# A change to a kernel

A Trainium2 kernel in raw Bass. Each change is traced through the code before it is run; then its result is given, and at the end why.

## The inputs

The reference program's inputs, by name, type and shape:

~~~text
x: float32 [16, 256, 256]
ctx_1024: float32 [16, 256, 256]
mask_BxS2_bf1: bool [16, 256]
mask_BxS2_bk0: bool [16, 256]
L0_xattn_w_q: float32 [256, 256]
L0_xattn_w_k: float32 [256, 64]
L0_xattn_w_v: float32 [256, 64]
L0_xattn_w_out: float32 [256, 256]
L0_ffn_dw_kernel: float32 [256, 1, 3]
L0_ffn_dw_bias: float32 [256]
L0_ffn_pw_w: float32 [256, 256]
L0_ffn_pw_b: float32 [256]
L0_ffn_router_w: float32 [8, 256]
L0_ffn_router_b: float32 [8]
L0_ffn_expert_w: float32 [8, 256, 256]
L0_ffn_expert_b: float32 [8, 256]
L0_ffn_out_w: float32 [256, 256]
L0_ffn_out_b: float32 [256]
L0_ffn_norm_w: float32 [256]
L0_ffn_ff_down_w: float32 [64, 256]
L0_ffn_ff_down_b: float32 [64]
L0_ffn_ff_up_w: float32 [256, 64]
L0_ffn_ff_up_b: float32 [256]
~~~

## The kernel

This version passes the check below. Parts that the changes do not touch are left out, as marked.

~~~python
import math
import numpy as np
import concourse.bass as bass
from concourse import mybir
from contextlib import ExitStack
F32 = mybir.dt.float32
F32R = mybir.dt.float32r
BF16 = mybir.dt.bfloat16
U32 = mybir.dt.uint32
U8 = mybir.dt.uint8
ALU = mybir.AluOpType
ACT = mybir.ActivationFunctionType
AX = mybir.AxisListType
B, T, D = 16, 256, 256
NH, NG, DH = 16, 4, 16
R = NH // NG
P = 128
NT, NK = T // P, D // P
NE, TOPK = 8, 2
HID = D // 4
HALF = DH // 2
LN_EPS, RMS_EPS = 1e-5, 1e-6
Q_TERMS = (0, 0, 1, 1, 0, 2)
K_TERMS = (0, 1, 0, 1, 2, 0)
MASK_ROW = len(Q_TERMS) * DH
MAX_ROW = MASK_ROW + 1
S_ROWS = MASK_ROW + 1
MAX_TERMS = 2
ST_ROWS = MAX_ROW + MAX_TERMS
MASKED = -float(2.0 ** 100)
W_SIZES = (("q", NK * D), ("out", NK * D), ("pw", NK * D), ("router", NK * NE), ("moe_out", NK * D),
# ... lines 32 to 36 left out
W_COLS = _at
EARLY = W_AT["q"][1]
MIDDLE = W_AT["experts"][0]
B_EXPERTS, B_MOE_OUT, B_UP, B_ROUTER = 0, NE * D, NE * D + D, NE * D + 2 * D
B_COLS = B_ROUTER + NE
BC_EXPERTS, BC_MOE_OUT, BC_UP, BC_ROUTER = 0, NE * D // P, NE * D // P + D // P, NE * D // P + 2 * D // P
BC_COLS = BC_ROUTER + 1
POOL_CONSTS = 11
WORK_COLS = 2 * NG * 2 * T + 2 * 2 * T + 9 * NT * D + 8 * D + T
CHUNKS = 8
Q_DMAS, K_DMAS = 2 * len(Q_TERMS) + 1, len(K_TERMS) + 1
def rope_tables():
    theta = np.float32(10000.0) ** (-np.arange(0, DH, 2, dtype=np.float32) / np.float32(DH))
    angle = (np.arange(T, dtype=np.float32)[:, None] * theta[None, :].astype(np.float32)).astype(np.float32)
    cos, sin = np.cos(angle).astype(np.float32).T, np.sin(angle).astype(np.float32).T
    scale = np.float32(1.0 / math.sqrt(DH))
    cq, sq = np.repeat(cos, NH, axis=0) * scale, np.repeat(sin, NH, axis=0) * scale
    ck, sk = np.repeat(cos, NG, axis=0), np.repeat(sin, NG, axis=0)
    q = np.stack([cq, cq, sq, -sq], axis=1)
    k = np.stack([np.concatenate([ck, ck]), np.concatenate([sk, -sk])], axis=1)
    return np.ascontiguousarray(q.astype(np.float32)), np.ascontiguousarray(k.astype(np.float32))
def build(nc, a, out):
    ctx = ExitStack()
    def sb(name, shape, dt=F32):
        return ctx.enter_context(nc.sbuf_tensor(name, shape, dt))[:]
    def ps(name, shape, dt=F32):
        return ctx.enter_context(nc.psum_tensor(name, shape, dt))[:]
    def sem(name):
        return ctx.enter_context(nc.semaphore(name))
    with ctx:
        work = sb("work", [P, WORK_COLS])
        carved = [0]
        def carve(*dims):
            n = math.prod(dims)
            view = work[:, carved[0]:carved[0] + n]
            carved[0] += n
            if len(dims) == 1:
                return view
            names = "a b c".split()[:len(dims)]
            return view.rearrange(f"p ({' '.join(names)}) -> p {' '.join(names)}",
                                  **dict(zip(names[1:], dims[1:])))
# ... lines 78 to 95 left out
        pw_b = sb("pw_b", [P, NK])
# ... lines 97 to 111 left out
        key_dram = nc.dram_tensor("key_rows", (B, T), BF16).ap()
        alive_dram = nc.dram_tensor("alive_rows", (B, T), BF16).ap()
# ... lines 114 to 155 left out
        cv_lo = sb("cv_lo", [P, NK, T], F32R)
        sp_ = carve(NK, T)
        u = carve(NK, T)
        u_hi = sb("u_hi", [P, 2, NK, T], F32R)
# ... lines 160 to 165 left out
        top_w = sb("top_w", [P, TOPK, NT])
        hot = sb("hot", [P, NT, 2, NE])
        rw = sb("rw", [P, 2, NT, NE])
        ys = carve(4, 2, D)
        acc = carve(NT, D)
        sq = carve(NT, D)
        ssum = sb("ssum", [P, NT])
        ms3 = sb("ms3", [P, NT])
        rstd3 = sb("rstd3", [P, NT])
        h = carve(NT, D)
        hx = carve(NT, D)
        hT_hi = sb("hT_hi", [P, NK, T], F32R)
        hT_lo = sb("hT_lo", [P, NK, T], F32R)
        cT_hi, cT_lo = hT_hi, hT_lo
        gl = carve(T)
        gl_hi = sb("gl_hi", [P, T], F32R)
        gl_lo = sb("gl_lo", [P, T], F32R)
        y = carve(NT, D)
        sc = [ps(f"sc{n}", [P, 1024]) for n in range(2)]
        e_bank = [ps(f"e{n}", [P, 512]) for n in range(2)]
        g_bank = [ps(f"g{n}", [P, 512]) for n in range(2)]
        names = """w_in wx_in wq_in wk_in small_in mask_in bias_in rope_in pool_const id_ready w_hi_ready w_lo_ready wx_hi_ready wx_lo_ready early_hi early_lo
            const_ready ident_cast bias_zero bias_step bias_rows_in mask_step mask_ready any_mm alive_ready mask_rows_out
            x_in0 x_in1 ctx_in0 ctx_in1 ln1_stats ln1_mv ln1_ve ln1_pow ln1_rstd xn_ready xT_mm xT_hi_ready xT_lo_ready kv_mm q_mm
            rope_q_step rope_k_step q_ready k_ready v_ready t0_ready r1_ready t1_ready t2_ready q_stack_in k_stack_in
            s_mm max_ready m_step m_ready mT_mm mT_ready m_rows_in st_mm exp_ready pv_mm o0_ready o1_ready oT_mm rec_ready on_ready
            onT_mm onT_hi_ready onT_lo_ready att_mm xres_in x1_ready
            ln2_stats ln2_mv ln2_ve ln2_rstd ln2_neg ln2_shift xn2_ready x2T_mm z_ready tap_ready conv_step cv_hi_ready cv_lo_ready pw_mm sp_ready
            u_ready u_hi_ready u_lo_ready rt_mm topv_ready topi_ready topd_ready th_ready rw_step rw_ready
            ex_mm ys_ready comb_step cT_mm cT_hi_ready cT_lo_ready ow_mm sq_ready ms_ready rstd3_ready h_ready hx_ready
            hT_mm hT_hi_ready hT_lo_ready dn_mm gl_ready gl_hi_ready gl_lo_ready up_mm y_ready out_done dve_settled pool_settled""".split()
        S = {n: sem(n) for n in names}
        def wait(eng, name, value):
            if isinstance(value, int) and value <= 0:
                return
            eng.wait_ge(S[name], value)
        def settled(eng, name):
            eng.sem_inc(S[name], 1)
        def live(b):
            return not isinstance(b, int) or 0 <= b < B
        def pipeline(eng, body):
            for b in (-1, 0, 1, 2, 3):
                body(b, b % 2)
            with eng.Fori(4, B - 3, 2) as b:
                body(b, 0)
                body(b + 1, 1)
            for b in (B - 2, B - 1, B, B + 1, B + 2):
                body(b, b % 2)
        def w(part, which):
            lo, hi = W_AT[which]
            return part[:, lo:hi]
        def w_late_k(which):
            lo, hi = W_AT[which]
            return w_late[:, lo - EARLY:hi - EARLY].rearrange("p (k n) -> p k n", k=NK)
        def w_k(part, which):
            return w(part, which).rearrange("p (k n) -> p k n", k=NK)
# ... lines 222 to 224 left out
        def _(sp):
            def load(b, p):
                wait(sp, "xn_ready", 2 * (b - 1))
                sp.dma_start(xin[:, p], a["x_tok"][b]).then_inc(S[f"x_in{p}"], 16)
                wait(sp, "kv_mm", b - 1)
                sp.dma_start(ctxin[:, p], a["ctx_T"][b]).then_inc(S[f"ctx_in{p}"], 16)
# ... lines 231 to 248 left out
            sp.dma_start(bias_c[0:NE, BC_ROUTER:BC_COLS], a["b_router"].rearrange("(p c) -> p c", p=NE)).then_inc(S["bias_in"], 16)
            sp.dma_start(w_late_k("out"), a["w_out"]).then_inc(S["w_in"], 16)
            sp.dma_start(w_late_k("pw"), a["w_pw"]).then_inc(S["w_in"], 16)
            sp.dma_start(w_late_k("router"), a["w_router"]).then_inc(S["w_in"], 16)
            sp.dma_start(w_late_k("moe_out"), a["w_moe_out"]).then_inc(S["w_in"], 16)
            sp.dma_start(w_late_k("down")[:, :, 0:HID], a["w_down"]).then_inc(S["w_in"], 16)
            sp.dma_start(up_late[0:HID], a["w_up"]).then_inc(S["w_in"], 16)
            sp.dma_start(w_late_k("experts"), a["w_experts"]).then_inc(S["wx_in"], 16)
            sp.dma_start(conv_w, a["conv_w"]).then_inc(S["small_in"], 16)
            sp.dma_start(conv_b, a["conv_b"]).then_inc(S["small_in"], 16)
            sp.dma_start(pw_b, a["b_pw"]).then_inc(S["small_in"], 16)
            sp.dma_start(down_b[0:HID], a["b_down"]).then_inc(S["small_in"], 16)
            sp.dma_start(norm_w, a["norm_w"].partition_broadcast(P)).then_inc(S["small_in"], 16)
            sp.wait_ge(S["mask_rows_out"], 32)
            sp.wait_ge(S["const_ready"], 4)
            sp.wait_ge(S["pool_const"], POOL_CONSTS)
            def bias_stack():
                sp.wait_ge(S["bias_step"], 4)
                for n in range(3):
                    for row, col, parts, cols in ((B_EXPERTS, BC_EXPERTS, P, NE * D // P), (B_MOE_OUT, BC_MOE_OUT, P, D // P),
                                                  (B_UP, BC_UP, P, D // P), (B_ROUTER, BC_ROUTER, NE, 1)):
                        sp.dma_start(bias_rows[n:n + 1, row:row + parts * cols],
                                     bias_t[n][0:parts, col:col + cols]).then_inc(S["bias_rows_in"], 16)
            def body(b, p):
# ... lines 273 to 299 left out
                if live(b + 1):
# ... lines 301 to 304 left out
                    for at, t in enumerate(Q_TERMS):
                        for half in range(2):
                            if t == 2 and not (isinstance(n, int) and n == 0):
                                row = at * DH + half * HALF
                                sp.dma_start(q_stack[row:row + HALF, o], qk_t[t][:, half]).then_inc(S["q_stack_in"], 16)
                if isinstance(b, int) and b == -1:
                    bias_stack()
            pipeline(sp, body)
            sp.wait_ge(S["out_done"], 16 * B)
        @block.gpsimd
        def _(pool):
# ... lines 316 to 323 left out
            def const(ins, value):
                ins.then_inc(S["pool_const"], 1)
                pool.wait_ge(S["pool_const"], value)
            g.memset(bias_c, 0.0).then_inc(S["bias_zero"], 1)
            pool.wait_ge(S["bias_zero"], 1)
            const(g.memset(down_b[HID:P], 0.0), 2)
            const(g.memset(w_late_k("down")[:, :, HID:P], 0.0), 3)
            const(g.memset(up_late[HID:P], 0.0), 4)
            const(g.memset(v_aug, 0.0), 5)
# ... lines 333 to 336 left out
            def later_consts():
                const(g.memset(k_stack[MASK_ROW:ST_ROWS], 1.0), 9)
                const(g.memset(bias_rows, 0.0), 10)
                const(g.memset(z, 0.0), 11)
            def ln1_scale(n):
                wait(pool, "ln1_mv", 2 * n + 2)
                wait(pool, "xn_ready", 2 * n)
                settled(pool, "pool_settled")
                g.tensor_scalar(ve1, mv1[:, :, 1], LN_EPS, 1.0, ALU.add, ALU.mult).then_inc(S["ln1_ve"], 1)
                wait(pool, "ln1_ve", n + 1)
                g.tensor_tensor(pw1, ve1, minus_half, ALU.pow).then_inc(S["ln1_pow"], 1)
                if isinstance(n, int) and n == 0:
                    pool.wait_ge(S["alive_ready"], 1)
                wait(pool, "ln1_pow", n + 1)
                g.tensor_tensor(rstd1, pw1, alive_tok[:, bass.ds(n, 1)].rearrange("p o q -> p (o q)"),
                                ALU.mult).then_inc(S["ln1_rstd"], 1)
            def body(b, p):
                o = 1 - p
                Fr, M1, M2 = live(b + 1), live(b - 1), live(b - 2)
                m1, m2, n = b - 1, b - 2, b + 1
                if isinstance(b, int) and b == -1:
                    ln1_scale(0)
                    pool.wait_ge(S["ln1_rstd"], 1)
                    later_consts()
                if Fr:
                    wait(pool, "rope_k_step", 3 * n + 3)
                    wait(pool, "t0_ready", n)
                    wait(pool, "r1_ready", n)
                    if isinstance(b, int) and b == -1:
                        pool.wait_ge(S["const_ready"], 4)
                    g.tensor_tensor(qk[0:64, 2], rk1, rk2, ALU.add).then_inc(S["k_ready"], 1)
                    wait(pool, "rope_q_step", 3 * n + 3)
                    wait(pool, "k_ready", n + 1)
                    g.tensor_tensor(qk[:, 0:2], rq1, rq2, ALU.add).then_inc(S["q_ready"], 1)
                    wait(pool, "t0_ready", n + 1)
                    wait(pool, "t1_ready", n)
                    g.tensor_tensor(qk_r, qk, qk_t[0], ALU.subtract).then_inc(S["r1_ready"], 1)
                if M1:
                    wait(pool, "ln2_ve", m1 + 1)
                    wait(pool, "ln2_mv", 2 * m1 + 2)
                    wait(pool, "xn2_ready", 2 * m1)
                    settled(pool, "pool_settled")
                    g.tensor_scalar(neg2, mv2[:, :, 0], -1.0, None, ALU.mult).then_inc(S["ln2_neg"], 1)
                    g.tensor_tensor(rstd2, ve2, minus_half, ALU.pow).then_inc(S["ln2_rstd"], 1)
                    wait(pool, "ln2_neg", m1 + 1)
                    wait(pool, "ln2_rstd", m1 + 1)
                    g.tensor_tensor(shift2, neg2, rstd2, ALU.mult).then_inc(S["ln2_shift"], 1)
                if M1:
                    wait(pool, "cv_hi_ready", m1 + 1)
                    wait(pool, "pw_mm", m1)
                    g.tensor_tensor(cv_lo, cv, cv_hi.bitcast(F32), ALU.subtract).then_inc(S["cv_lo_ready"], 1)
                if M1:
                    wait(pool, "sp_ready", 2 * m1 + 2)
                    wait(pool, "u_hi_ready", m1)
                    wait(pool, "u_lo_ready", m1)
                    g.tensor_tensor(u, z[:, :, 2:T + 2], sp_, ALU.add).then_inc(S["u_ready"], 1)
                if Fr:
                    wait(pool, "t1_ready", n + 1)
                    wait(pool, "q_stack_in", 16 * Q_DMAS * n)
                    wait(pool, "k_stack_in", 16 * K_DMAS * n)
                    g.tensor_tensor(qk_t[2], qk_r, qk_t[1], ALU.subtract).then_inc(S["t2_ready"], 1)
                if M2:
                    wait(pool, "sq_ready", 2 * m2 + 2)
                    settled(pool, "pool_settled")
                    g.tensor_scalar(ms3, ssum, 1.0 / D, RMS_EPS, ALU.mult, ALU.add).then_inc(S["ms_ready"], 1)
                    wait(pool, "ms_ready", m2 + 1)
                    wait(pool, "h_ready", 2 * m2)
                    g.tensor_tensor(rstd3, ms3, minus_half, ALU.pow).then_inc(S["rstd3_ready"], 1)
                if live(b + 2):
                    ln1_scale(b + 2)
                if M1:
                    wait(pool, "topv_ready", 2 * m1 + 2)
                    g.tensor_tensor(top_d, top_v[:, :, 1], top_v[:, :, 0], ALU.subtract).then_inc(S["topd_ready"], 1)
                    wait(pool, "topi_ready", 2 * m1 + 2)
                    wait(pool, "rw_step", 7 * m1)
                    settled(pool, "pool_settled")
                    g.tensor_copy(top_f, top_i[:, :, 0:TOPK]).then_inc(S["rw_step"], 1)
                if M1:
                    wait(pool, "th_ready", m1 + 1)
                    settled(pool, "pool_settled")
                    g.tensor_scalar(top_w[:, 0], top_th, -0.5, 0.5, ALU.mult, ALU.add).then_inc(S["rw_step"], 1)
                    g.tensor_scalar(top_w[:, 1], top_th, 0.5, 0.5, ALU.mult, ALU.add).then_inc(S["rw_step"], 1)
                    wait(pool, "rw_step", 7 * m1 + 3)
                    wait(pool, "rw_ready", 2 * m1)
                    settled(pool, "pool_settled")
                    for q in range(NT):
                        for k in range(TOPK):
                            g.tensor_scalar(hot[:, q, k], iota8, top_f[:, q, k:k + 1], top_w[:, k, q:q + 1],
                                            ALU.is_equal, ALU.mult).then_inc(S["rw_step"], 1)
                    wait(pool, "rw_step", 7 * m1 + 7)
                    wait(pool, "comb_step", 16 * (m1 - 1))
                    for q in range(NT):
                        g.tensor_tensor(rw[:, o, q], hot[:, q, 0], hot[:, q, 1], ALU.add).then_inc(S["rw_ready"], 1)
                if M2:
                    wait(pool, "h_ready", 2 * m2 + 2)
                    wait(pool, "y_ready", m2)
                    g.tensor_tensor(hx, h, x1[:, p], ALU.add).then_inc(S["hx_ready"], 1)
                    wait(pool, "gl_hi_ready", m2 + 1)
                    wait(pool, "up_mm", m2)
# ... lines 436 to 438 left out
        def _(act):
# ... lines 440 to 445 left out
            def ys_chunk(b, e):
                m = b - 2
                wait(act, "ex_mm", CHUNKS * m + e + 1)
                wait(act, "comb_step", 16 * m + max(0, 4 * ((e - 4) // 2) + 4))
                s.activation(ys[:, e % 4].rearrange("p a d -> p (a d)"), e_bank[e % 2],
                             ACT.Silu).then_inc(S["ys_ready"], 1)
            def exp_chunk(b, c):
                r = c // 2
                wait(act, "st_mm", CHUNKS * b + c + 1)
                wait(act, "pv_mm", 4 * b + r - 1)
                s.activation(probs[:, r % 2, 2 * (c % 2):2 * (c % 2) + 2].rearrange("p g n -> p (g n)"), sc[c % 2],
                             ACT.Exp).then_inc(S["exp_ready"], 1)
            def copy(dst, src, done):
                s.activation(dst, src, ACT.Copy).then_inc(S[done], 1)
            def flat(x):
                return x.rearrange("p k n -> p (k n)")
            def first_hi(n):
                wait(act, "xT_mm", n + 1)
                wait(act, "q_mm", n)
                wait(act, "xT_lo_ready", n)
                copy(flat(xT_hi), g_bank[0], "xT_hi_ready")
            def body(b, p):
                o = 1 - p
                A, Fr, M1, M2 = live(b), live(b + 1), live(b - 1), live(b - 2)
                m1, m2, n = b - 1, b - 2, b + 1
                if isinstance(b, int) and b == -1:
                    first_hi(0)
                if M2:
                    act.preload_act_table(ACT.Silu)
                if M1:
                    wait(act, "onT_mm", m1 + 1)
                    wait(act, "att_mm", m1)
                    wait(act, "onT_lo_ready", m1)
                    copy(flat(onT_hi), g_bank[0], "onT_hi_ready")
                if Fr:
                    wait(act, "q_ready", n + 1)
# ... lines 482 to 495 left out
                if Fr:
                    wait(act, "r1_ready", n + 1)
                    wait(act, "t2_ready", n)
                    copy(flat(qk_t[1]), flat(qk_r), "t1_ready")
                    if isinstance(n, int) and n == 0:
                        for term, ready in ((1, "t1_ready"), (2, "t2_ready")):
                            wait(act, ready, 1)
# ... lines 503 to 508 left out
                if M2:
                    ys_chunk(b, 2)
                if M1:
                    wait(act, "ln2_shift", m1 + 1)
                    wait(act, "x1_ready", m1 + 1)
                    wait(act, "x2T_mm", m1)
                    for q in range(NT):
                        s.activation(xn2[:, q], x1[:, o, q], ACT.Identity, bias=shift2[:, q:q + 1],
                                     scale=rstd2[:, q:q + 1]).then_inc(S["xn2_ready"], 1)
                if M2:
                    for e in range(3, 5):
                        ys_chunk(b, e)
                if M1:
                    wait(act, "x2T_mm", m1 + 1)
                    wait(act, "u_ready", m1)
                    wait(act, "conv_step", 4 * m1)
                    s.activation(z[:, :, 2:T + 2], g_bank[0].rearrange("p (k n) -> p k n", k=NK),
                                 ACT.Copy).then_inc(S["z_ready"], 1)
                    if isinstance(b, int) and b == 1:
                        act.wait_ge(S["small_in"], 80)
                        act.wait_ge(S["wx_lo_ready"], 1)
                    wait(act, "cv_hi_ready", m1)
                    wait(act, "cv_lo_ready", m1)
                    for k in range(NK):
                        s.activation(cv[:, k], g_bank[0][:, k * T:(k + 1) * T], ACT.Identity, scale=conv_w[:, k, 2:3],
                                     bias=conv_b[:, k:k + 1]).then_inc(S["tap_ready"], 1)
                if M2:
                    ys_chunk(b, 5)
                    ys_chunk(b, 6)
                if M1:
                    wait(act, "conv_step", 4 * m1 + 4)
                    wait(act, "pw_mm", m1)
                    wait(act, "cv_lo_ready", m1)
                    copy(flat(cv_hi), flat(cv), "cv_hi_ready")
                if M2:
                    ys_chunk(b, 7)
                if A:
                    wait(act, "mT_mm", b + 1)
                    wait(act, "m_rows_in", 16 * b)
                    copy(mT, g_bank[1].bitcast(BF16)[0:MAX_TERMS * NH, 0:T], "mT_ready")
                    wait(act, "q_stack_in", 16 * Q_DMAS * (b + 1))
                    wait(act, "mT_ready", b + 1)
                    s.dma_start(q_stack[MAX_ROW:MAX_ROW + MAX_TERMS, p], mT).then_inc(S["m_rows_in"], 16)
                if M1:
                    if isinstance(b, int) and b == 1:
                        act.wait_ge(S["small_in"], 80)
                    wait(act, "pw_mm", m1 + 1)
                    for k in range(NK):
                        s.activation(sp_[:, k], g_bank[0][:, k * T:(k + 1) * T], ACT.Silu,
                                     bias=pw_b[:, k:k + 1]).then_inc(S["sp_ready"], 1)
                if A:
                    act.preload_act_table(ACT.Exp)
                    exp_chunk(b, 0)
                    exp_chunk(b, 1)
                if M2:
                    wait(act, "cT_mm", m2 + 1)
                    wait(act, "dn_mm", m2)
                    wait(act, "hT_lo_ready", m2)
                    copy(flat(cT_hi), e_bank[1], "cT_hi_ready")
                if M1:
                    wait(act, "u_ready", m1 + 1)
                    wait(act, "ow_mm", m1 - 1)
                    copy(flat(u_hi[:, o]), flat(u), "u_hi_ready")
                if A:
                    exp_chunk(b, 2)
                    exp_chunk(b, 3)
                if M2:
                    wait(act, "ow_mm", m2 + 1)
                    wait(act, "ms_ready", m2)
                    wait(act, "sq_ready", 2 * m2)
                    for q in range(NT):
                        s.activation(sq[:, q], e_bank[1][:, q * D:(q + 1) * D], ACT.Square,
                                     accum_out=ssum[:, q:q + 1]).then_inc(S["sq_ready"], 1)
                if A:
                    exp_chunk(b, 4)
                    exp_chunk(b, 5)
                if M1:
                    wait(act, "topd_ready", m1 + 1)
                    wait(act, "rw_step", 7 * m1)
                    s.activation(top_th, top_d, ACT.Tanh, scale=0.5).then_inc(S["th_ready"], 1)
                if A:
                    exp_chunk(b, 6)
                    exp_chunk(b, 7)
                if M2:
                    wait(act, "hT_mm", m2 + 1)
                    copy(flat(hT_hi), e_bank[1], "hT_hi_ready")
                if live(b + 2):
                    first_hi(b + 2)
                if isinstance(b, int) and b == -1:
                    act.wait_ge(S["w_in"], 16 * (len(W_SIZES) - 2))
                    copy(w_hi[:, EARLY:MIDDLE], w_late[:, 0:MIDDLE - EARLY], "w_hi_ready")
                    act.wait_ge(S["wx_in"], 16)
                    copy(w_hi[:, MIDDLE:], w_late[:, MIDDLE - EARLY:], "wx_hi_ready")
                if A:
                    wait(act, "pv_mm", 4 * b + 4)
                    wait(act, "oT_mm", 2 * b)
                    copy(o_sb[:, 1], g_bank[1], "o1_ready")
                if M2:
                    act.preload_act_table(ACT.Gelu)
                    wait(act, "dn_mm", m2 + 1)
                    wait(act, "gl_lo_ready", m2)
                    s.activation(gl, e_bank[1][:, 0:T], ACT.Gelu, bias=down_b[:, 0:1]).then_inc(S["gl_ready"], 1)
                    wait(act, "gl_ready", m2 + 1)
                    wait(act, "up_mm", m2)
                    copy(gl_hi, gl, "gl_hi_ready")
            pipeline(act, body)
        @block.vector
        def _(dve):
            v = nc.vector
            v.memset(wk, 0.0).then_inc(S["const_ready"], 1)
            v.memset(ones_f, 1.0).then_inc(S["const_ready"], 1)
            v.memset(zero_c, 0.0).then_inc(S["const_ready"], 1)
            v.memset(qk, 0.0).then_inc(S["const_ready"], 1)
            def link(ins, name, value):
                ins.then_inc(S[name], 1)
                dve.wait_ge(S[name], value)
            def alive():
                dve.wait_ge(S["any_mm"], 1)
                v.tensor_tensor(alive_tok, tok_m, e_bank[0][:, 0:B].unsqueeze(2).to_broadcast([P, B, NT]),
                                ALU.mult).then_inc(S["alive_ready"], 1)
                dve.wait_ge(S["early_hi"], 1)
                v.tensor_tensor(w(w_lo, "q"), w_q, w(w_hi, "q").bitcast(F32), ALU.subtract).then_inc(S["early_lo"], 1)
            def late_biases():
                dve.wait_ge(S["bias_in"], 64)
                link(v.tensor_copy(bias_t[0], bias_c), "bias_step", 1)
                link(v.tensor_tensor(bias_r, bias_c, bias_t[0], ALU.subtract), "bias_step", 2)
                link(v.tensor_copy(bias_t[1], bias_r), "bias_step", 3)
                link(v.tensor_tensor(bias_t[2], bias_r, bias_t[1], ALU.subtract), "bias_step", 4)
            def flat(x):
                return x.rearrange("p k n -> p (k n)")
            def lo_part(dst, src, hi, hi_ready, n, done):
                dve.wait_ge(S[hi_ready], n + 1)
                v.tensor_tensor(flat(dst), src, flat(hi).bitcast(F32), ALU.subtract).then_inc(S[done], 1)
            def maxima(b, c):
                q, g = c // NG, c % NG
                wait(dve, "s_mm", CHUNKS * b + c + 1)
                if c == 0:
                    wait(dve, "m_step", b)
                    wait(dve, "m_ready", b)
                v.tensor_reduce(mx[:, q, R * g:R * g + R], sc[(c + 1) % 2].rearrange("p (r n) -> p r n", r=R),
                                axis=AX.X, op=ALU.max).then_inc(S["max_ready"], 1)
            def combine(b, p, pair):
                m = b - 2
                wait(dve, "ys_ready", CHUNKS * m + 2 * pair + 2)
                if pair == 0:
                    wait(dve, "rw_ready", 2 * m + 2)
                for k in range(2):
                    for q in range(NT):
                        done = 16 * m + 4 * pair + 2 * k + q
                        src = ys[:, (2 * pair + q) % 4, k]
                        weight = rw[:, p, q, 2 * pair + k:2 * pair + k + 1]
                        if pair > 0 or k > 0:
                            wait(dve, "comb_step", 16 * m + max(4 * pair + 2 * k + q - 1, 2))
                            v.scalar_tensor_tensor(acc[:, q], src, weight, acc[:, q], ALU.mult,
                                                   ALU.add).then_inc(S["comb_step"], 1)
            def ln1_stats(n, h):
                wait(dve, f"x_in{h}", 8 * (n - h) + 16)
                wait(dve, "ln1_mv", 2 * n)
                for q in range(NT):
                    v.bn_stats(st1[:, q], xin[:, h, q]).then_inc(S["ln1_stats"], 1)
                wait(dve, "ln1_stats", 2 * n + 2)
                wait(dve, "ln1_ve", n)
                wait(dve, "xn_ready", 2 * n)
                settled(dve, "dve_settled")
                for q in range(NT):
                    v.bn_aggr(mv1[:, q], st1[:, q]).then_inc(S["ln1_mv"], 1)
            def ln1_apply(n, h):
                wait(dve, "ln1_mv", 2 * n + 2)
                wait(dve, "ln1_rstd", n + 1)
                wait(dve, "xT_mm", n)
                for q in range(NT):
                    v.tensor_scalar(xn[:, q], xin[:, h, q], mv1[:, q, 0:1], rstd1[:, q:q + 1], ALU.subtract,
                                    ALU.mult).then_inc(S["xn_ready"], 1)
            ln1_stats(0, 0)
            dve.wait_ge(S["mask_in"], 48)
# ... lines 684 to 688 left out
            def mask_rows():
                v.tensor_copy(qry_m, qry_m8).then_inc(S["mask_step"], 1)
                link(v.tensor_scalar(key_pen, key_m, -1.0, -MASKED, ALU.add, ALU.mult), "mask_step", 6)
                v.tensor_scalar(key_row, key_pen, any_key, None, ALU.mult).then_inc(S["mask_ready"], 1)
                v.tensor_scalar(alive_row, qry_m, any_key, None, ALU.mult).then_inc(S["mask_ready"], 1)
            def rope_k_part(n, o):
                if isinstance(n, int) and n == 0:
# ... lines 696 to 699 left out
                ks = e_bank[0]
                v.tensor_tensor(rk1, ks[0:64, 0:T], rope_k[:, 0], ALU.mult).then_inc(S["rope_k_step"], 1)
                v.tensor_tensor(rk2[32:64], ks[0:32, 0:T], rope_k[0:32, 1], ALU.mult).then_inc(S["rope_k_step"], 1)
                v.tensor_tensor(rk2[0:32], ks[32:64, 0:T], rope_k[32:64, 1], ALU.mult).then_inc(S["rope_k_step"], 1)
                wait(dve, "pv_mm", 4 * (n - 1))
                v.tensor_copy(v_aug[:, o, :, :, 0:DH],
                              ks[:, T:T + NT * NG * DH].rearrange("p (t g d) -> p t g d", t=NT, g=NG)).then_inc(S["v_ready"], 1)
            def rope_q_part(n):
                wait(dve, "q_mm", n + 1)
                wait(dve, "q_ready", n)
                qs = g_bank[1]
                v.tensor_tensor(flat(rq1), qs, flat(rope_q[:, 0:2]), ALU.mult).then_inc(S["rope_q_step"], 1)
                v.tensor_tensor(rq2[:, 1], qs[:, 0:T], rope_q[:, 2], ALU.mult).then_inc(S["rope_q_step"], 1)
                v.tensor_tensor(rq2[:, 0], qs[:, T:2 * T], rope_q[:, 3], ALU.mult).then_inc(S["rope_q_step"], 1)
            def body(b, p):
                o = 1 - p
# ... lines 716 to 718 left out
                if isinstance(b, int) and b == -1:
                    alive()
                    mask_rows()
                    ln1_apply(0, 0)
                    lo_part(xT_lo, g_bank[0], xT_hi, "xT_hi_ready", 0, "xT_lo_ready")
                if Fr:
                    rope_k_part(n, o)
                if M1:
                    wait(dve, "on_ready", 2 * m1)
                    oq = [sc[0][:, q * 512:(q + 1) * 512].rearrange("p (r g d) -> p r g d", r=R, g=NG) for q in range(NT)]
# ... lines 729 to 733 left out
                    for q in range(NT):
                        v.tensor_tensor(on[:, q].rearrange("p (g r d) -> p r g d", g=NG, r=R), oq[q][:, :, :, 0:DH],
                                        rec[:, q].rearrange("p (r g) -> p r g", r=R).unsqueeze(3).to_broadcast([P, R, NG, DH]),
                                        ALU.mult).then_inc(S["on_ready"], 1)
                if Fr:
                    rope_q_part(n)
                if isinstance(b, int) and b == -1:
                    late_biases()
                    dve.wait_ge(S["small_in"], 80)
                if M3:
                    wait(dve, "up_mm", m3 + 1)
                    wait(dve, "hx_ready", m3 + 1)
                    wait(dve, "out_done", 16 * m3)
                    v.tensor_tensor(flat(y), e_bank[1], flat(hx), ALU.add).then_inc(S["y_ready"], 1)
                if A:
                    maxima(b, 0)
                    maxima(b, 1)
                if M1:
                    wait(dve, "att_mm", m1)
                    lo_part(onT_lo, g_bank[0], onT_hi, "onT_hi_ready", m1, "onT_lo_ready")
                if M1:
                    wait(dve, "att_mm", m1 + 1)
                    wait(dve, "xres_in", 16 * (m1 + 1))
                    wait(dve, "hx_ready", m1 - 1)
                    wait(dve, "xn2_ready", 2 * (m1 - 1))
                    v.tensor_tensor(flat(x1[:, o]), g_bank[1], flat(xres), ALU.add).then_inc(S["x1_ready"], 1)
                    wait(dve, "x1_ready", m1 + 1)
                    wait(dve, "ln2_mv", 2 * m1)
                    for q in range(NT):
                        v.bn_stats(st2[:, q], x1[:, o, q]).then_inc(S["ln2_stats"], 1)
                    wait(dve, "ln2_stats", 2 * m1 + 2)
                    wait(dve, "ln2_ve", m1)
                    wait(dve, "ln2_shift", m1)
                    settled(dve, "dve_settled")
                    for q in range(NT):
                        v.bn_aggr(mv2[:, q], st2[:, q]).then_inc(S["ln2_mv"], 1)
                    wait(dve, "ln2_mv", 2 * m1 + 2)
                    wait(dve, "ln2_rstd", m1)
                    v.tensor_scalar(ve2, mv2[:, :, 1], LN_EPS, None, ALU.add).then_inc(S["ln2_ve"], 1)
                if A:
                    maxima(b, 2)
                if M2:
                    combine(b, p, 0)
                if A:
                    maxima(b, 3)
                    maxima(b, 4)
                if M2:
                    combine(b, p, 1)
                if M1:
                    wait(dve, "z_ready", m1 + 1)
                    for tap in (1, 0):
                        for k in range(NK):
                            if tap == 1:
                                wait(dve, "tap_ready", 2 * m1 + k + 1)
                            else:
                                wait(dve, "conv_step", 4 * m1 + k + 1)
                            v.scalar_tensor_tensor(cv[:, k], z[:, k, tap:T + tap], conv_w[:, k, tap:tap + 1], cv[:, k],
                                                   ALU.mult, ALU.add).then_inc(S["conv_step"], 1)
                if A:
                    maxima(b, 5)
                    maxima(b, 6)
                    maxima(b, 7)
                    wait(dve, "max_ready", CHUNKS * (b + 1))
                    wait(dve, "mT_mm", b)
                    link(v.tensor_scalar(mx_t[:, :, 0:NH], mx, -1.0, None, ALU.mult), "m_step", b + 1)
                    v.scalar_tensor_tensor(mx_t[:, :, NH:2 * NH], mx, -1.0, mx_t[:, :, 0:NH], ALU.mult,
                                           ALU.subtract).then_inc(S["m_ready"], 1)
                if M2:
                    combine(b, p, 2)
                    combine(b, p, 3)
                if M2:
                    wait(dve, "dn_mm", m2)
                    lo_part(cT_lo, e_bank[1], cT_hi, "cT_hi_ready", m2, "cT_lo_ready")
                if M1:
                    wait(dve, "u_ready", m1 + 1)
                    lo_part(u_lo[:, o], flat(u), u_hi[:, o], "u_hi_ready", m1, "u_lo_ready")
                if L1:
                    ln1_stats(b + 2, p)
                if isinstance(b, int) and b == 0:
                    dve.wait_ge(S["w_hi_ready"], 1)
                    v.tensor_tensor(w_lo[:, EARLY:MIDDLE], w_late[:, 0:MIDDLE - EARLY],
                                    w_hi[:, EARLY:MIDDLE].bitcast(F32), ALU.subtract).then_inc(S["w_lo_ready"], 1)
                    dve.wait_ge(S["wx_hi_ready"], 1)
                    v.tensor_tensor(w_lo[:, MIDDLE:], w_late[:, MIDDLE - EARLY:],
                                    w_hi[:, MIDDLE:].bitcast(F32), ALU.subtract).then_inc(S["wx_lo_ready"], 1)
                if M2:
                    wait(dve, "rstd3_ready", m2 + 1)
                    wait(dve, "hT_mm", m2)
                    wait(dve, "hx_ready", m2)
                    for q in range(NT):
                        v.scalar_tensor_tensor(h[:, q], e_bank[1][:, q * D:(q + 1) * D], rstd3[:, q:q + 1], norm_w,
                                               ALU.mult, ALU.mult).then_inc(S["h_ready"], 1)
                if M1:
                    wait(dve, "rt_mm", m1 + 1)
                    wait(dve, "topd_ready", m1)
                    settled(dve, "dve_settled")
                    for q in range(NT):
                        v.max(top_v[:, q], g_bank[1][:, q * NE:(q + 1) * NE]).then_inc(S["topv_ready"], 1)
                    wait(dve, "topv_ready", 2 * m1 + 2)
                    wait(dve, "rw_step", 7 * m1)
                    settled(dve, "dve_settled")
                    for q in range(NT):
                        v.max_index(top_i[:, q], top_v[:, q], g_bank[1][:, q * NE:(q + 1) * NE]).then_inc(S["topi_ready"], 1)
                if A:
                    wait(dve, "pv_mm", 4 * b + 2)
                    wait(dve, "oT_mm", 2 * b)
                    v.tensor_copy(o_sb[:, 0], g_bank[0]).then_inc(S["o0_ready"], 1)
                if L1:
                    ln1_apply(b + 2, p)
# ... lines 843 to 845 left out
                if L1:
                    wait(dve, "q_mm", b + 2)
                    lo_part(xT_lo, g_bank[0], xT_hi, "xT_hi_ready", b + 2, "xT_lo_ready")
            pipeline(dve, body)
        @block.tensor
        def _(pe):
# ... lines 852 to 858 left out
            def mm3(dst, l_hi, l_lo, r_hi, r_lo, start, stop):
                t.matmul(dst, l_hi, r_hi, start=start, stop=False)
                t.matmul(dst, l_hi, r_lo, start=False, stop=False)
                return t.matmul(dst, l_lo, r_hi, start=False, stop=stop)
            def bias(dst, at, n, stop=True):
                return t.matmul(dst, ones_b, bias_rows[:, at:at + n], start=False, stop=stop)
            def transposes(dst, src, done):
                for k in range(NK):
                    for q in range(NT):
                        last = t.transpose(dst[:, k * T + q * P:k * T + (q + 1) * P], src[:, q, k * P:(k + 1) * P], ident)
                last.then_inc(S[done], 1)
            def token_major(dst, l_hi, l_lo, which, q):
                for k in range(NK):
                    last = mm3(dst, l_hi[:, k, q * P:(q + 1) * P], l_lo[:, k, q * P:(q + 1) * P],
                               w_k(w_hi, which)[:, k], w_k(w_lo, which)[:, k], k == 0, k == NK - 1)
                return last
            def scores(b, p, c):
                q, g = c // NG, c % NG
                if c == 0:
                    if isinstance(b, int) and b == 0:
                        pe.wait_ge(S["pool_const"], POOL_CONSTS)
                    wait(pe, "exp_ready", CHUNKS * b)
                    wait(pe, "q_stack_in", 16 * Q_DMAS * (b + 1))
                    wait(pe, "k_stack_in", 16 * K_DMAS * (b + 1))
                elif c == 1:
                    wait(pe, "on_ready", 2 * b)
                else:
                    wait(pe, "max_ready", CHUNKS * b + c - 1)
                for r in range(R):
                    last = t.matmul(sc[(c + 1) % 2][:, r * T:(r + 1) * T],
                                    q_stack[0:S_ROWS, p, R * g + r, q * P:(q + 1) * P],
                                    k_stack[0:S_ROWS, p, g], start=True, stop=True)
                last.then_inc(S["s_mm"], 1)
            def scores_T(b, p, r):
                half, kt = r // 2, r % 2
                for j in range(2):
                    c = 2 * r + j
                    if c == 0:
                        wait(pe, "m_rows_in", 16 * (b + 1))
                    elif c >= 2:
                        wait(pe, "exp_ready", CHUNKS * b + c - 1)
                    for i in range(2):
                        g = 2 * j + i
                        last = t.matmul(sc[c % 2][:, i * 512:(i + 1) * 512],
                                        k_stack[0:ST_ROWS, p, g, kt * P:(kt + 1) * P],
                                        q_stack[0:ST_ROWS, p, R * g + 2 * half:R * g + 2 * half + 2],
                                        start=True, stop=True)
                    last.then_inc(S["st_mm"], 1)
            def values(b, p, r):
                half, kt = r // 2, r % 2
                wait(pe, "exp_ready", CHUNKS * b + 2 * r + 2)
                if r == 0:
                    wait(pe, "sp_ready", 2 * b)
                elif r == 2:
                    wait(pe, "topi_ready", 2 * b)
                for g in range(NG):
                    last = t.matmul(g_bank[half][32 * g:32 * g + 32], v_aug[:, p, kt, g], probs[:, r % 2, g],
                                    start=(kt == 0), stop=(kt == NT - 1))
                last.then_inc(S["pv_mm"], 1)
            def experts(b, p, e):
                m = b - 2
                q, ec = e % 2, e // 2
                if e == 0:
                    wait(pe, "ys_ready", CHUNKS * m)
                    if isinstance(b, int) and b == 2:
                        pe.wait_ge(S["wx_lo_ready"], 1)
                    if live(b + 1):
                        wait(pe, "rope_k_step", 3 * b + 6)
                        wait(pe, "v_ready", b + 2)
                elif e == 1:
                    wait(pe, "y_ready", m)
                else:
                    wait(pe, "ys_ready", CHUNKS * m + e - 1)
                for k in range(NK):
                    at = slice(ec * 512, (ec + 1) * 512)
                    mm3(e_bank[e % 2], u_hi[:, p, k, q * P:(q + 1) * P], u_lo[:, p, k, q * P:(q + 1) * P],
                        w_k(w_hi, "experts")[:, k, at], w_k(w_lo, "experts")[:, k, at], k == 0, False)
                bias(e_bank[e % 2], B_EXPERTS + ec * 512, 512).then_inc(S["ex_mm"], 1)
            def keys(n, h):
                wait(pe, f"ctx_in{h}", 8 * (n - h) + 16)
                wait(pe, "v_ready", n)
                wait(pe, "rope_k_step", 3 * n)
                for k in range(NK):
                    t.matmul(e_bank[0][:, 0:T], wk[:, k], ctxin[:, h, k], start=(k == 0), stop=(k == NK - 1))
            def body(b, p):
                o = 1 - p
                A, Fr = live(b), live(b + 1)
                M1, M2, M3 = live(b - 1), live(b - 2), live(b - 3)
                m1, m2, m3, n = b - 1, b - 2, b - 3, b + 1
                if isinstance(b, int) and b == -1:
                    wait(pe, "xn_ready", 2)
                    transposes(g_bank[0], xn, "xT_mm")
                    pe.wait_ge(S["wk_in"], 32)
                    keys(0, 0)
                if Fr:
# ... lines 954 to 958 left out
                    last.then_inc(S["kv_mm"], 1)
                if M1:
                    wait(pe, "o0_ready", m1 + 1)
                    wait(pe, "o1_ready", m1 + 1)
# ... lines 963 to 968 left out
                if Fr:
                    wait(pe, "xT_lo_ready", n + 1)
                    wait(pe, "o1_ready", b)
                    wait(pe, "rope_q_step", 3 * n)
                    if isinstance(n, int) and n == 0:
                        pe.wait_ge(S["early_lo"], 1)
                    for half in range(2):
                        for k in range(NK):
                            at = slice(half * P, (half + 1) * P)
                            last = mm3(g_bank[1][:, half * T:(half + 1) * T], w_k(w_hi, "q")[:, k, at],
                                       w_k(w_lo, "q")[:, k, at], xT_hi[:, k], xT_lo[:, k], k == 0, k == NK - 1)
                    last.then_inc(S["q_mm"], 1)
# ... lines 981 to 1023 left out
                if M1:
                    wait(pe, "xn2_ready", 2 * m1 + 2)
                    transposes(g_bank[0], xn2, "x2T_mm")
                if M2:
# ... lines 1028 to 1045 left out
                if M1:
                    wait(pe, "cv_lo_ready", m1 + 1)
                    wait(pe, "tap_ready", 2 * m1 + 2)
                    for half in range(NK):
                        for k in range(NK):
                            at = slice(half * P, (half + 1) * P)
                            last = mm3(g_bank[0][:, half * T:(half + 1) * T], w_k(w_hi, "pw")[:, k, at],
                                       w_k(w_lo, "pw")[:, k, at], cv_hi[:, k], cv_lo[:, k], k == 0, k == NK - 1)
                    last.then_inc(S["pw_mm"], 1)
                if live(b + 2):
                    if M2:
# ... lines 1057 to 1153 left out
def kernel(**inputs):
    import concourse.bacc as _bacc
    from concourse.bass_utils import run_bass_kernel_spmd as _run
    arrays = layouts(inputs)
    nc = _bacc.Bacc("TRN2", target_bir_lowering=False, num_devices=1)
    args = {k: nc.dram_tensor(f"in_{k}", v.shape, mybir.dt.from_np(v.dtype), kind="ExternalInput").ap()
            for k, v in arrays.items()}
    out = nc.dram_tensor("out_y", (B, P, NT, D), F32, kind="ExternalOutput").ap()
    build(nc, args, out)
    r = _run(nc, [{f"in_{k}": v for k, v in arrays.items()}], core_ids=[0])
    y = r.results[0]["out_y"]
    return np.ascontiguousarray(y.transpose(0, 2, 1, 3).reshape(B, T, D))
~~~

## The check

Each version is built for the chip and then run in the instruction-level simulator with its race detector on. The run must end, and the outputs must be finite and agree with the reference within bounds. A version can fail by a data race, a semaphore race, a deadlock, NaN or inf, wrong values, a read of memory that it has not written, or a refusal by the build. The simulator fills memory that was never written with NaN and refuses most reads of bytes that still belong to an earlier tile. The race detector takes semaphore waits and drains, with what follows from them, as order. Queue order serves between TensorE's matmuls and transposes, except in the row-tile case below; on another engine it does not order a compute instruction's write after an earlier compute instruction's read, whatever the distance. It also counts as data races, when nothing orders them, two engines on one PSUM bank and 32-partition quadrant, reads included; two matmuls from different row tiles of one tiling mode into one bank and quadrant; and two Pool instructions in which different Q7 cores both read or both write the same 16 partitions, the cores being counted from each operand's start partition. A wait on an engine's compute instruction covers its earlier compute instructions. Most reads of SBUF or PSUM bytes last written under another tensor's name are refused, padding included.

## Change 1, to the kernel above

~~~diff
--- before.py
+++ after.py
@@ -190,7 +190,7 @@
             rope_q_step rope_k_step q_ready k_ready v_ready t0_ready r1_ready t1_ready t2_ready q_stack_in k_stack_in
             s_mm max_ready m_step m_ready mT_mm mT_ready m_rows_in st_mm exp_ready pv_mm o0_ready o1_ready oT_mm rec_ready on_ready
             onT_mm onT_hi_ready onT_lo_ready att_mm xres_in x1_ready
-            ln2_stats ln2_mv ln2_ve ln2_rstd ln2_neg ln2_shift xn2_ready x2T_mm z_ready tap_ready conv_step cv_hi_ready cv_lo_ready pw_mm sp_ready
+            ln2_stats ln2_mv ln2_ve ln2_rstd ln2_neg ln2_shift xn2_ready x2T_mm z_ready tap_ready conv_step cv_hi_ready cv_lo_ready pw_mm sp_ready silu_step pw_half
             u_ready u_hi_ready u_lo_ready rt_mm topv_ready topi_ready topd_ready th_ready rw_step rw_ready
             ex_mm ys_ready comb_step cT_mm cT_hi_ready cT_lo_ready ow_mm sq_ready ms_ready rstd3_ready h_ready hx_ready
             hT_mm hT_hi_ready hT_lo_ready dn_mm gl_ready gl_hi_ready gl_lo_ready up_mm y_ready out_done dve_settled pool_settled""".split()
@@ -385,8 +385,13 @@
                     wait(pool, "cv_hi_ready", m1 + 1)
                     wait(pool, "pw_mm", m1)
                     g.tensor_tensor(cv_lo, cv, cv_hi.bitcast(F32), ALU.subtract).then_inc(S["cv_lo_ready"], 1)
-                if M1:
-                    wait(pool, "sp_ready", 2 * m1 + 2)
+                if isinstance(b, int) and b == -1:
+                    pool.wait_ge(S["w_in"], 16 * (len(W_SIZES) - 2))
+                    g.tensor_scalar(w_late_k("pw"), w_late_k("pw"), 0.5, None, ALU.mult).then_inc(S["pw_half"], 1)
+                    pool.wait_ge(S["small_in"], 80)
+                    g.tensor_scalar(pw_b, pw_b, 0.5, None, ALU.mult).then_inc(S["pw_half"], 1)
+                if M1:
+                    wait(pool, "silu_step", 4 * m1 + 4)
                     wait(pool, "u_hi_ready", m1)
                     wait(pool, "u_lo_ready", m1)
                     g.tensor_tensor(u, z[:, :, 2:T + 2], sp_, ALU.add).then_inc(S["u_ready"], 1)
@@ -549,15 +554,15 @@
                     wait(act, "q_stack_in", 16 * Q_DMAS * (b + 1))
                     wait(act, "mT_ready", b + 1)
                     s.dma_start(q_stack[MAX_ROW:MAX_ROW + MAX_TERMS, p], mT).then_inc(S["m_rows_in"], 16)
-                if M1:
-                    if isinstance(b, int) and b == 1:
-                        act.wait_ge(S["small_in"], 80)
+                if A:
+                    act.preload_act_table(ACT.Exp)
+                if M1:
                     wait(act, "pw_mm", m1 + 1)
+                    wait(act, "u_ready", m1)
                     for k in range(NK):
-                        s.activation(sp_[:, k], g_bank[0][:, k * T:(k + 1) * T], ACT.Silu,
+                        s.activation(sp_[:, k], g_bank[0][:, k * T:(k + 1) * T], ACT.Tanh,
                                      bias=pw_b[:, k:k + 1]).then_inc(S["sp_ready"], 1)
                 if A:
-                    act.preload_act_table(ACT.Exp)
                     exp_chunk(b, 0)
                     exp_chunk(b, 1)
                 if M2:
@@ -596,6 +601,7 @@
                     first_hi(b + 2)
                 if isinstance(b, int) and b == -1:
                     act.wait_ge(S["w_in"], 16 * (len(W_SIZES) - 2))
+                    act.wait_ge(S["pw_half"], 2)
                     copy(w_hi[:, EARLY:MIDDLE], w_late[:, 0:MIDDLE - EARLY], "w_hi_ready")
                     act.wait_ge(S["wx_in"], 16)
                     copy(w_hi[:, MIDDLE:], w_late[:, MIDDLE - EARLY:], "wx_hi_ready")
@@ -801,6 +807,17 @@
                 if M2:
                     combine(b, p, 2)
                     combine(b, p, 3)
+                if M1:
+                    if isinstance(b, int) and b == 1:
+                        dve.wait_ge(S["pw_half"], 2)
+                    for op in (ALU.mult, ALU.add):
+                        for k in range(NK):
+                            if op == ALU.mult:
+                                wait(dve, "sp_ready", 2 * m1 + 2)
+                            else:
+                                wait(dve, "silu_step", 4 * m1 + k + 1)
+                            v.scalar_tensor_tensor(sp_[:, k], g_bank[0][:, k * T:(k + 1) * T], pw_b[:, k:k + 1], sp_[:, k],
+                                                   ALU.add, op).then_inc(S["silu_step"], 1)
                 if M2:
                     wait(dve, "dn_mm", m2)
                     lo_part(cT_lo, e_bank[1], cT_hi, "cT_hi_ready", m2, "cT_lo_ready")
@@ -908,7 +925,7 @@
                 half, kt = r // 2, r % 2
                 wait(pe, "exp_ready", CHUNKS * b + 2 * r + 2)
                 if r == 0:
-                    wait(pe, "sp_ready", 2 * b)
+                    wait(pe, "silu_step", 4 * b)
                 elif r == 2:
                     wait(pe, "topi_ready", 2 * b)
                 for g in range(NG):
~~~

### Trace

1. Hunks in order.
 - Names: semaphores `silu_step` and `pw_half` added.
 - Pool: at b = -1, two in-place `tensor_scalar` multiplies by 0.5, on the `pw` columns of `w_late` and on `pw_b`, each incrementing `pw_half`. The `u` add now waits for `silu_step` 4*m1+4 instead of `sp_ready`.
 - ACT: the Exp preload moves ahead of the `sp_` block, `Silu` becomes `Tanh`, the `small_in` wait at b = 1 goes, and `u_ready` m1 is added. At b = -1 a wait on `pw_half` 2 precedes the `w_hi` copies.
 - DVE: four `scalar_tensor_tensor` per m1, reading `g_bank[0]`, `pw_b` and `sp_` and writing `sp_`.
 - PE: `values` with r == 0 waits for `silu_step` 4*b.

2. Arithmetic. With halved weights and bias, let s = x/2, where x is the old pre-activation. ACT writes tanh(s). The first DVE pass forms (g + pw_b)*tanh(s) = s*tanh(s), and the second (g + pw_b) + s*tanh(s) = s(1 + tanh(s)). That equals x*sigmoid(x), the old Silu. Halving is exact in fp32, and the hi/lo split scales with it. Values agree unless the halving runs twice or is missed.

3. Does the halving run once, on landed data? The condition is `isinstance(b, int) and b == -1`, met once in `pipeline`. The DMAs on `w_in` are out, pw, router, moe_out, down and up: six, value 96. `len(W_SIZES) - 2` is the target ACT already uses, and six fits a list of eight that excludes q and experts. `small_in` has five DMAs, 80. Both waits are for full totals, so both tensors have landed. The DMA page of the Trainium skill says only the full count means that all data landed.

4. Is every reader of `w_late` pw after the halving? ACT's `copy(w_hi[:, EARLY:MIDDLE], ...)` follows `act.wait_ge(S["pw_half"], 2)`. DVE's `w_lo` subtraction waits for `w_hi_ready`, hence follows too. The Pool memset of the `down` columns touches other columns. No unordered access remains here.

5. Readers of `pw_b`: ACT's Tanh bias at b = 1 lost `small_in` 80, but ACT passed `pw_half` 2 at b = -1, and Pool increments the second time only after its `small_in` wait. DVE waits for `pw_half` 2 at b = 1 before its first read. Nothing writes `pw_b` later. That closes the removed wait.

6. Can Pool stall at b = -1? Before the new waits it has done `ln1_scale(0)`, `later_consts()` (`pool_const` 11), `k_ready`, `q_ready` and `r1_ready`. SP issues the `w_in` and `small_in` DMAs before its wait on `POOL_CONSTS`, so they need nothing later from Pool. ACT waits for `t2_ready` 1 in the same body; Pool reaches it after those DMAs. ACT's `pw_half` wait is later still. No cycle is visible.

7. The new Pool `tensor_scalar` has no `settled(pool, "pool_settled")`, while every earlier Pool `tensor_scalar` directly behind a wait has one, even with a single wait (`th_ready`, `sq_ready`). Does correctness need it? `settled` is a plain `sem_inc`, and neither `pool_settled` nor `dve_settled` is waited on in any printed line. The wait itself gives the order, as it does for `g.memset` after `bias_zero`. The Trainium skill does not say what else the increment would serve. This stays a residual doubt about the builder only.

8. `sp_` per m1. m1 = 0 (b = 1): ACT writes both halves, `sp_ready` = 2. DVE mult waits for 2 and writes k = 0, 1, so `silu_step` = 2; the adds wait for 1 and 2, ending at 4. Pool's `u` waits for 4. m1 = 1: ACT waits for `u_ready` 1, which implies Pool's read and hence all four DVE writes are finished. DVE then waits for `sp_ready` 4. m1 = 15: adds wait for 61 and 62, and the final count is 64, which is Pool's target. Each read-after-write on DVE has its own wait, as the VectorE page requires when it warns that DRAIN does not make same-engine reads safe.

9. Operand rules: each DVE instruction has one PSUM tensor input (`g_bank[0]`), one SBUF tensor input and an SBUF `[P, 1]` scalar, all from partition 0. The PSUM page allows at most one PSUM tensor input. Pool touches only SBUF. In-place operands match exactly.

10. `g_bank[0]` conflicts. DVE reads after both Tanh reads, by `sp_ready` 2*m1+2. The next printed PE write is `values` r == 0 at body b, waiting for `silu_step` 4*b = 4*m1+4; that covers DVE and, through it, ACT. At b = 0 the value is 0 and the wait is skipped, with no Tanh or new DVE pass having read the bank yet. At b = 16 `values` does not run, and no printed write to this bank follows. `first_hi` reads the bank after `xT_mm`, where b+2 live means the `values` of body b also exist. Lines 981 to 1023 and 1057 to 1153, which hold part of the PE order, are left out.

11. Could the later `silu_step` close a cycle? On DVE the passes follow `maxima(b, 7)`, `m_ready` and `combine` 2 and 3. ACT's Tanh already stood behind `mT_mm`, which follows from `m_ready`. The combines need `ys_ready` 8*m+8, from `ys_chunk(b, 7)`, which ACT issues before Tanh. They also need `rw_ready` from the previous body. So DVE needs nothing behind ACT's `exp_chunk` or Pool's `u`.

12. Downstream: ACT's chunks 0 and 1 need `pv_mm` 4*b-1, from the previous body, and chunks 2 and 3 need 4*b. Chunk 4 needs 4*b+1, which `values` r == 0 gives after `silu_step`. ACT's `u_hi` copy waits for `u_ready`, which needs only DVE's passes and Pool. DVE waits for `cT_hi_ready` only after its passes. Pool's delayed `t2_ready` for n = b+1 feeds `q_stack` of the next body, not this one. No cycle appears.

13. Activation table: the ScalarE page lists tanh in `exp_and_others`, so Exp then Tanh then Exp keeps one set. At b = 16, A is false and no Exp preload precedes Tanh; the same page says the back end puts a load before any activation needing one. The router's Tanh is in the same position at b = 16.

14. Weighing: no fault follows from the printed lines. The riskiest new access is DVE's read of `g_bank[0]` against PE's next write, closed by `wait(pe, "silu_step", 4 * b)`. The `sp_` rewrite is closed by ACT's `u_ready` m1. The remaining doubt lies in unseen PE order and the missing `settled`. A pass is expected.

Verdict before the run: it passes the check (chance of passing: 77 in 100).

### Result

The version passed the check. It also gave the right result on a Trainium2 chip.

## Why change 1 passed

A near version failed with a data race:

~~~text
PsumBankConflict: PSUM bank conflict (core 0): DVE READ(g0) and the earlier Activation READ(g0) both use PSUM bank 6, partitions 0-31, and nothing orders them: the earlier instruction is Activation instruction #42 and engine DVE is only synchronized with Activation instructions through #41.
Prior Instruction I-1179 : ACT Activation out=[dt.float32@work_set+6400:[[12032, 128], [1, 256]]] in=[dt.float32@g0_set+256:[[512, 128], [1, 256]], dt.float32@pw_b_set+1:[[2, 128], [1, 1]], 1, 0] func=ActivationFunctionType.Tanh  update:S[sp_ready]++1
[cut]
~~~

From that version to this one:

~~~diff
--- before.py
+++ after.py
@@ -814,5 +814,5 @@
                         for k in range(NK):
                             if op == ALU.mult:
-                                wait(dve, "sp_ready", 2 * m1 + k + 1)
+                                wait(dve, "sp_ready", 2 * m1 + 2)
                             else:
                                 wait(dve, "silu_step", 4 * m1 + k + 1)
~~~

The place most easily broken is the DVE block's first read of `g_bank[0]`. ACT's two Tanh instructions read both column halves of that same bank, each raising `sp_ready`. The PSUM page states that two different engines on one bank and quadrant at once collide, reads against reads included, even at disjoint columns. So DVE's pass over k = 0 must follow both Tanh instructions, although its data needs only the first. `wait(dve, "sp_ready", 2 * m1 + 2)` does that.

The near version waited for `2 * m1 + k + 1`. At k = 0 DVE could then read bank 6 while ACT's second Tanh still read it. The message names exactly that pair: the prior instruction reads `g0_set+256` with Tanh and updates `sp_ready`, it is Activation instruction #42, and DVE is synchronised only through #41.

On the other side, `wait(pe, "silu_step", 4 * b)` in `values` keeps PE's printed write to `g_bank[0]` behind all four DVE reads. The passes through `sp_` are ordered by `silu_step` 4*m1+k+1 on DVE, by 4*m1+4 for Pool's `u`, and by ACT's `u_ready` m1 before the next Tanh.

The trace in hindsight. The forecast was right. Step 10 decided it: "DVE reads after both Tanh reads, by `sp_ready` 2*m1+2", the very line the near version weakens; step 14 ranked the bank's PE side first instead. Step 11 is right in "They also need `rw_ready` from the previous body": `combine` waits for `2 * m + 2` with m = b-2, and Pool's M1 block with m1 = b-2 runs in body b-1. One clause of step 10, "b+2 live means the `values` of body b also exist", is false at b = -1, where b+2 = 1 is live but `values` does not run; it does no harm, since M1 is false there and the new passes do not run either. Step 10 rested partly on left-out PE lines, and step 13 on the back end's table loads. The pass settles step 7's doubt about the missing `settled` for the build and simulator; the chip's right result is also reported.

To carry over. When a second engine starts reading a PSUM bank that another engine reads in several instructions, check that its first read waits for the last of them in that bank and quadrant, not just for the one whose data it needs.
